# A change to a kernel

A Trainium2 kernel in Tile for eight cores. Each change is traced through the code before it is run; then its result is given, and at the end why.

## The inputs

From the reference program:

~~~python
kernel_name = 'mk_decoder_preln_d1_seqx_r2_d578eb'
~~~

The reference program's inputs, by name, type and shape, before any split over the cores:

~~~text
x: bfloat16 [8, 512, 512]
ctx_1024: bfloat16 [8, 512, 512]
L0_attn_W_attn: bfloat16 [512, 1536]
L0_attn_b_attn: bfloat16 [1536]
L0_attn_W_proj: bfloat16 [512, 512]
L0_attn_b_proj: bfloat16 [512]
L0_attn_q_gamma: bfloat16 [32]
L0_attn_q_beta: bfloat16 [32]
L0_attn_k_gamma: bfloat16 [32]
L0_attn_k_beta: bfloat16 [32]
L0_xattn_Wq: bfloat16 [512, 512]
L0_xattn_bq: bfloat16 [512]
L0_xattn_Wk: bfloat16 [512, 512]
L0_xattn_bk: bfloat16 [512]
L0_xattn_Wv: bfloat16 [512, 512]
L0_xattn_bv: bfloat16 [512]
L0_xattn_Wo: bfloat16 [512, 512]
L0_xattn_bo: bfloat16 [512]
L0_ffn_w_gate: bfloat16 [2048, 512]
L0_ffn_w_up: bfloat16 [2048, 512]
L0_ffn_w_down: bfloat16 [512, 2048]
~~~

## The kernel

This version passes the check below.

~~~python
import contextlib
import concourse.bass as bass
import concourse.tile as tile
from concourse import mybir
DT = mybir.dt
F32, BF16, FP16 = DT.float32, DT.bfloat16, DT.float16
ALU = mybir.AluOpType
AF = mybir.ActivationFunctionType
AX = mybir.AxisListType
MESH = ("core_a", "core_b", "hbm")
P, T, D, H, HD, INNER = 128, 512, 512, 16, 32, 2048
NT = T // P
NC = D // P
UH = 4
NU = NT * H // UH
UT = H // UH
NCH = 8
EPS = 1e-5
NEG = -1e30
CAUSAL = -1e9
SCALE = HD ** -0.5
GROUPS = [list(range(8))]
def input_shard_spec():
    return {
        "x": (MESH, None, None),
        "ctx_1024": (MESH, None, None),
        "L0_ffn_w_gate": (MESH, None),
        "L0_ffn_w_up": (MESH, None),
        "L0_ffn_w_down": (None, MESH),
    }
def kernel(tc, ins, outs):
    nc = tc.nc
    out = outs[0]
    V, S, G, PE = nc.vector, nc.scalar, nc.gpsimd, nc.tensor
    with contextlib.ExitStack() as es:
        cp = es.enter_context(tc.sbuf_pool(name="const", bufs=1))
        wp = es.enter_context(tc.sbuf_pool(name="work", bufs=2))
        sp = es.enter_context(tc.sbuf_pool(name="small", bufs=4))
        ps_a = es.enter_context(tc.psum_pool(name="ps_a", bufs=2))
        ps_b = es.enter_context(tc.psum_pool(name="ps_b", bufs=2))
        ps_d = es.enter_context(tc.psum_pool(name="ps_d", bufs=2))
        ps_o = es.enter_context(tc.psum_pool(name="ps_o", bufs=1))
        ps_m = es.enter_context(tc.psum_pool(name="ps_m", bufs=1))
        pro_stack = contextlib.ExitStack()
        pro = pro_stack.enter_context(tc.sbuf_pool(name="pro", bufs=1))
        wide = [False]
        turn = [0]
        def pm(shape, dtype=F32):
            if not wide[0]:
                return ps_m.tile(shape, dtype, name="m")
            turn[0] += 1
            pool, nm = ((ps_a, "a"), (ps_b, "b"), (ps_a, "a"), (ps_b, "b"), (ps_m, "m"))[turn[0] % 5]
            return pool.tile(shape, dtype, name=nm)
        x_sb = cp.tile([P, NT, D], BF16, name="x_sb")
        xr = ins["x"][0].rearrange("(t p) d -> p t d", p=P)
        nc.sync.dma_start(out=x_sb[:, 0:2], in_=xr[:, 0:2])
        wattn = pro.tile([P, NC, 3 * D], BF16, name="wattn")
        war = ins["L0_attn_W_attn"][:, :].rearrange("(c p) o -> p c o", p=P)
        for c in range(NC):
            nc.scalar.dma_start(out=wattn[:, c], in_=war[:, c])
        nc.sync.dma_start(out=x_sb[:, 2:4], in_=xr[:, 2:4])
        rvec = {}
        for n, w in (("L0_attn_b_attn", 3 * D), ("L0_attn_q_gamma", HD), ("L0_attn_q_beta", HD), ("L0_attn_k_gamma", HD),
                     ("L0_attn_k_beta", HD), ("L0_xattn_bk", D), ("L0_xattn_bv", D), ("L0_xattn_bq", D),
                     ("L0_attn_b_proj", D), ("L0_xattn_bo", D)):
            rvec[n] = cp.tile([1, w], BF16, name="row" + n)
        small = list(rvec)
        def load_rows(names):
            for n in names:
                nc.sync.dma_start(out=rvec[n][:], in_=ins[n][:].unsqueeze(0))
        load_rows(small[0:5])
        ctxT = pro.tile([P, NC, T], BF16, name="ctxT")
        nc.sync.dma_start_transpose(out=ctxT[:], in_=ins["ctx_1024"][0])
        wT = {}
        for n in ("Wk", "Wv", "Wq", "Wo"):
            wT[n] = (pro if n in ("Wk", "Wv") else cp).tile([P, NC, D], BF16, name="wT" + n)
        for n in ("Wk", "Wv"):
            nc.sync.dma_start_transpose(out=wT[n][:], in_=ins["L0_xattn_" + n][:, :])
        load_rows(small[5:])
        wproj = cp.tile([P, NC, D], BF16, name="wproj")
        nc.sync.dma_start(out=wproj[:], in_=ins["L0_attn_W_proj"][:, :].rearrange("(c p) o -> p c o", p=P))
        nc.sync.dma_start_transpose(out=wT["Wq"][:], in_=ins["L0_xattn_Wq"][:, :])
        wl = pro.tile([P, 3, 1024], BF16, name="wl")
        nc.sync.dma_start_transpose(out=wl[:, 0].rearrange("p (c o) -> p c o", c=NC), in_=ins["L0_ffn_w_gate"][:, :])
        nc.sync.dma_start_transpose(out=wl[:, 1].rearrange("p (c o) -> p c o", c=NC), in_=ins["L0_ffn_w_up"][:, :])
        nc.sync.dma_start_transpose(out=wl[:, 2].rearrange("p (c o) -> p c o", c=2), in_=ins["L0_ffn_w_down"][:, :])
        nc.sync.dma_start_transpose(out=wT["Wo"][:], in_=ins["L0_xattn_Wo"][:, :])
        def const(shape, dtype, name, value):
            t = cp.tile(shape, dtype, name=name)
            V.memset(t[:], value)
            return t
        neghalf = const([P, 1], F32, "neghalf", -0.5)
        eps_col = const([P, 1], F32, "eps_col", EPS)
        magic = const([P, 1], F32, "magic", -1536.0)
        ident = const([P, P], BF16, "ident", 0.0)
        G.affine_select(out=ident[:], in_=ident[:], compare_op=ALU.not_equal, fill=1.0, base=0, pattern=[[-1, P]], channel_multiplier=1)
        cmask = const([P, P], BF16, "cmask", 0.0)
        G.affine_select(out=cmask[:], in_=cmask[:], compare_op=ALU.is_ge, fill=CAUSAL, base=0, pattern=[[-1, P]], channel_multiplier=1)
        hmask = const([P, 4], F32, "hmask", 1.0)
        G.affine_select(out=hmask[:], in_=hmask[:], compare_op=ALU.is_ge, fill=0.0, base=0, pattern=[[-HD, 4]], channel_multiplier=1)
        G.affine_select(out=hmask[:], in_=hmask[:], compare_op=ALU.is_ge, fill=0.0, base=HD - 1, pattern=[[HD, 4]], channel_multiplier=-1)
        ones_row = const([1, P], BF16, "ones_row", 1.0)
        ones_bf = const([P, P], BF16, "ones_bf", 1.0)
        ones_f = const([P, P], F32, "ones_f", 1.0)
        blk = const([P, P], BF16, "blk", 1.0 / HD)
        V.tensor_tensor(blk[:].rearrange("p (a b) -> p a b", a=4), blk[:].rearrange("p (a b) -> p a b", a=4),
                        hmask[:].unsqueeze(2).to_broadcast([P, 4, HD]), ALU.mult)
        cen = cp.tile([P, P], BF16, name="cen")
        V.tensor_tensor(cen[:], ident[:], blk[:], ALU.subtract)
        ident16 = cp.tile([P, P], FP16, name="ident16")
        V.tensor_copy(ident16[:], ident[:])
        tgt = cp.tile([P, UH, 8], F32, name="tgt")
        for j in range(8):
            V.memset(tgt[:, :, j:j + 1], float(2 * (31 - j) - T - 1))
        def ln_stats(src):
            st = sp.tile([P, 6], F32, name="st")
            V.bn_stats(st[:], src)
            mv = sp.tile([P, 2], F32, name="mv")
            V.bn_aggr(mv[:], st[:])
            rs = sp.tile([P, 2], F32, name="rs")
            V.tensor_scalar(rs[:, 0:1], mv[:, 1:2], EPS, None, ALU.add)
            G.tensor_tensor(rs[:, 0:1], rs[:, 0:1], neghalf[:], ALU.pow)
            V.tensor_scalar(rs[:, 1:2], mv[:, 0:1], rs[:, 0:1], -1.0, ALU.mult, ALU.mult)
            return rs
        def transpose_tile(dst, src, n):
            for a in range(0, n, 4):
                pt = pm([P, 4, P], BF16)
                for c in range(4):
                    PE.transpose(pt[:, c], src[:, (a + c) * P:(a + c + 1) * P], ident[:])
                S.copy(dst[:, a:a + 4], pt[:])
        def transpose_q(dst, src, n):
            for a in range(0, n, 4):
                pt = pm([P, 4, P], FP16)
                for c in range(4):
                    PE.transpose(pt[:, c], src[:, (a + c) * P:(a + c + 1) * P], ident16[:])
                S.activation(dst[:, a:a + 4], pt[:], AF.Identity, bias=magic[:])
        wide[0] = True
        hT = pro.tile([P, NC, T], BF16, name="hT")
        for t in range(NT):
            rs = ln_stats(x_sb[:, t])
            h = wp.tile([P, D], BF16, name="h")
            S.activation(h[:], x_sb[:, t], AF.Identity, bias=rs[:, 1:2], scale=rs[:, 0:1])
            transpose_tile(hT[:, :, t * P:(t + 1) * P], h[:], NC)
        pc0 = ps_d.tile([P, 20], F32, name="d")
        def column(j, row):
            PE.matmul(pc0[:, j:j + 1], row, ones_row[0:1, 0:1], start=True, stop=True)
        for j in range(8):
            column(j, rvec["L0_attn_b_attn"][:, j * P:(j + 1) * P])
        for j, n in enumerate(("q_gamma", "q_beta", "k_gamma", "k_beta")):
            rep = cp.tile([1, 4, HD], BF16, name="rep" + n)
            V.tensor_copy(rep[:], rvec["L0_attn_" + n][:].unsqueeze(1).to_broadcast([1, 4, HD]))
            column(8 + j, rep[:].rearrange("p a b -> p (a b)"))
        for j in range(4):
            column(12 + j, rvec["L0_xattn_bk"][:, j * P:(j + 1) * P])
            column(16 + j, rvec["L0_xattn_bq"][:, j * P:(j + 1) * P])
        colf = cp.tile([P, 20], F32, name="colf")
        V.tensor_copy(colf[:], pc0[:])
        V.tensor_scalar(colf[:, 8:10], colf[:, 8:10], SCALE, None, ALU.mult)
        V.tensor_scalar(colf[:, 16:20], colf[:, 16:20], SCALE, None, ALU.mult)
        qT = cp.tile([P, 4, T], BF16, name="qT")
        kpad = cp.tile([P, H, T], BF16, name="kpad")
        for b in (0, 4, 1, 5, 2, 6, 3, 7):
            pq = pm([P, T])
            for c in range(NC):
                PE.matmul(pq[:], wattn[:, c, b * P:(b + 1) * P], hT[:, c], start=c == 0, stop=c == NC - 1)
            raw = pro.tile([P, T], BF16, name="qraw", bufs=2)
            V.tensor_scalar(raw[:], pq[:], colf[:, b:b + 1], None, ALU.add)
            pc = ps_d.tile([P, T], F32, name="d")
            PE.matmul(pc[:], cen[:], raw[:], start=True, stop=True)
            sq = pro.tile([P, T], BF16, name="sq", bufs=2)
            S.activation(sq[:], pc[:], AF.Square)
            pv = pm([P, T])
            PE.matmul(pv[:], blk[:], sq[:], start=True, stop=True)
            rstd = pro.tile([P, T], F32, name="rstd", bufs=2)
            S.activation(rstd[:], pv[:], AF.Abs_reciprocal_sqrt, bias=eps_col[:])
            j = 8 if b < 4 else 10
            qn = pro.tile([P, T], BF16, name="qn", bufs=2)
            V.scalar_tensor_tensor(qn[:], pc[:], colf[:, j:j + 1], rstd[:], ALU.mult, ALU.mult)
            if b < 4:
                V.tensor_scalar(qT[:, b], qn[:], colf[:, j + 1:j + 2], None, ALU.add)
            else:
                for r in range(4):
                    G.tensor_scalar(kpad[:, (b - 4) * 4 + r], qn[:], colf[:, j + 1:j + 2], hmask[:, r:r + 1], ALU.add, ALU.mult)
        vaug = cp.tile([P, NT, H, HD + 1], BF16, name="vaug")
        G.memset(vaug[:, :, :, HD:HD + 1], 1.0)
        for t in range(NT):
            pv = pm([P, D])
            for c in range(NC):
                PE.matmul(pv[:], hT[:, c, t * P:(t + 1) * P], wattn[:, c, 2 * D:], start=c == 0, stop=False)
            PE.matmul(pv[:], ones_row[:], rvec["L0_attn_b_attn"][:, 2 * D:], start=False, stop=True)
            S.copy(vaug[:, t, :, 0:HD], pv[:].rearrange("p (h d) -> p h d", h=H))
        xkpad = cp.tile([P, H, T], BF16, name="xkpad")
        xvaug = cp.tile([P, NT, H, HD + 1], BF16, name="xvaug")
        def context_kv():
            for b in range(4):
                pk = pm([P, T])
                for c in range(NC):
                    PE.matmul(pk[:], wT["Wk"][:, c, b * P:(b + 1) * P], ctxT[:, c], start=c == 0, stop=c == NC - 1)
                kt = pro.tile([P, T], BF16, name="qn", bufs=2)
                S.activation(kt[:], pk[:], AF.Identity, bias=colf[:, 12 + b:13 + b])
                for r in range(4):
                    V.tensor_scalar(xkpad[:, b * 4 + r], kt[:], hmask[:, r:r + 1], None, ALU.mult)
            G.memset(xvaug[:, :, :, HD:HD + 1], 1.0)
            for t in range(NT):
                pv = pm([P, D])
                for c in range(NC):
                    PE.matmul(pv[:], ctxT[:, c, t * P:(t + 1) * P], wT["Wv"][:, c], start=c == 0, stop=False)
                PE.matmul(pv[:], ones_row[:], rvec["L0_xattn_bv"][:], start=False, stop=True)
                S.copy(xvaug[:, t, :, 0:HD], pv[:].rearrange("p (h d) -> p h d", h=H))
        wscale = cp.tile([P, 9], F32, name="wscale")
        wall = cp.tile([P, 8, 3, 1024], BF16, name="wall")
        def ffn_weights():
            parts = cp.tile([P, 4], F32, name="wparts")
            V.memset(parts[:], 0.0)
            for wi in range(3):
                junk = pro.tile([P, 1024], BF16, name="junk")
                S.activation(junk[:], wl[:, wi], AF.Abs, accum_out=parts[:, wi:wi + 1])
            allp = cp.tile([P, 8, 4], F32, name="allp")
            with tc.collective(replica_groups=GROUPS, shared_outs=[allp[:]], sems=1) as cc:
                cc.remote_dma_broadcast_einops(allp[:], parts[:], remote_sem=cc.sems[0], repeat="R p f -> S p R f")
                cc.wait_inc(cc.sems[0], 16, acquire=[allp[:]])
            tot = cp.tile([P, 4], F32, name="wtot")
            V.tensor_reduce(tot[:], allp[:].rearrange("p r f -> p f r"), AX.X, ALU.add)
            pt = pm([P, 4])
            PE.matmul(pt[:, 0:3], ones_f[:], tot[:, 0:3], start=True, stop=True)
            V.tensor_scalar(wscale[:, 0:3], pt[:, 0:3], 1.0 / (D * INNER), 1e-5, ALU.mult, ALU.max)
            V.tensor_scalar(wscale[:, 3:6], wscale[:, 0:3], 0.5, None, ALU.mult)
            V.tensor_scalar(wscale[:, 6:9], wscale[:, 0:3], -0.5, None, ALU.mult)
            for wi in range(3):
                neg = pro.tile([P, 1024], BF16, name="junk")
                V.tensor_scalar(neg[:], wl[:, wi], wscale[:, 6 + wi:7 + wi], None, ALU.is_lt)
                V.scalar_tensor_tensor(wl[:, wi], wl[:, wi], wscale[:, 3 + wi:4 + wi], neg[:], ALU.is_gt, ALU.subtract)
            with tc.collective(replica_groups=GROUPS, shared_outs=[wall[:]], sems=1) as cc:
                cc.remote_dma_broadcast_einops(wall[:].rearrange("p r a b -> p r (a b)"), wl[:].rearrange("p a b -> p (a b)"),
                                               remote_sem=cc.sems[0], repeat="R p f -> S p R f")
                cc.wait_inc(cc.sems[0], 16, acquire=[wall[:]])
        x1s, xqs, x2s, osb, selfo = {}, {}, {}, {}, {}
        outr = out.rearrange("r (t p) d -> t p r d", p=P)
        obank = ps_o.tile([P, 3, UH, HD + 1], F32, name="obank")
        def normalize(o, o_ps):
            rec = sp.tile([P, UH, 1], F32, name="rec")
            V.reciprocal(rec[:], o_ps[:, :, HD:HD + 1])
            V.tensor_tensor(o, o_ps[:, :, 0:HD], rec[:].to_broadcast([P, UH, HD]), ALU.mult)
        def project(o, w, brow):
            oT = wp.tile([P, NC, P], BF16, name="oT")
            transpose_tile(oT[:], o[:].rearrange("p h d -> p (h d)"), NC)
            pp = pm([P, D])
            for c in range(NC):
                PE.matmul(pp[:], oT[:, c], w[:, c], start=c == 0, stop=False)
            PE.matmul(pp[:], ones_row[:], brow[:], start=False, stop=True)
            return pp
        def self_head(i, h):
            nk = i + 1
            if h == 0:
                selfo[i] = wp.tile([P, H, HD], BF16, name="o"), sp.tile([P, H], F32, name="mx")
            o, mx = selfo[i]
            if h % UH == 0:
                selfo["ps"] = obank[:, 0]
            s = ps_a.tile([P, T], F32, name="a")
            PE.matmul(s[:, 0:nk * P], qT[:, h // 4, i * P:nk * P], kpad[:, h, 0:nk * P], start=True, stop=False)
            PE.matmul(s[:, i * P:nk * P], ident[:], cmask[:], start=False, stop=True)
            V.tensor_reduce(mx[:, h:h + 1], s[:, 0:nk * P], AX.X, ALU.max)
            dg = wp.tile([P, P], BF16, name="dg", bufs=4)
            G.tensor_scalar(dg[:], ident[:], mx[:, h:h + 1], -1.0, ALU.mult, ALU.mult)
            st = ps_d.tile([P, 4, P], F32, name="d")
            for j in range(nk):
                PE.matmul(st[:, j], kpad[:, h, j * P:(j + 1) * P], qT[:, h // 4, i * P:nk * P], start=True, stop=False)
                PE.matmul(st[:, j], ones_bf[:], dg[:], start=False, stop=j != i)
                if j == i:
                    PE.matmul(st[:, j], cmask[:], ident[:], start=False, stop=True)
            pT = wp.tile([P, 4, P], BF16, name="pT", bufs=3)
            S.activation(pT[:, 0:nk], st[:, 0:nk], AF.Exp)
            for j in range(nk):
                PE.matmul(selfo["ps"][:, h % UH], pT[:, j], vaug[:, j, h], start=j == 0, stop=j == nk - 1)
            if h % UH == UH - 1:
                normalize(o[:, h - UH + 1:h + 1], selfo["ps"])
        def self_out(i):
            pp = project(selfo[i][0], wproj, rvec["L0_attn_b_proj"])
            x1 = wp.tile([P, D], F32, name="x1", bufs=4)
            V.tensor_tensor(x1[:], pp[:], x_sb[:, i], ALU.add)
            rs = ln_stats(x1[:])
            h2 = wp.tile([P, D], BF16, name="h")
            G.tensor_scalar(h2[:], x1[:], rs[:, 0:1], rs[:, 1:2], ALU.mult, ALU.add)
            h2T = wp.tile([P, NC, P], BF16, name="h2T")
            transpose_tile(h2T[:], h2[:], NC)
            xq = wp.tile([P, 4, P], BF16, name="xq", bufs=3)
            pq = pm([P, 4, P])
            for b in range(4):
                for c in range(NC):
                    PE.matmul(pq[:, b], wT["Wq"][:, c, b * P:(b + 1) * P], h2T[:, c], start=c == 0, stop=c == NC - 1)
            for b in range(4):
                S.activation(xq[:, b], pq[:, b], AF.Identity, bias=colf[:, 16 + b:17 + b], scale=SCALE)
            x1s[i], xqs[i] = x1, xq
        negs, y8s, thr, ops, cands, tops = {}, {}, {}, {}, {}, {}
        cnts = cp.tile([P, NU, UH], F32, name="cnts")
        def scores(pool, nm, u, k):
            h = (u % UT) * UH + k
            s = pool.tile([P, T], F32, name=nm)
            PE.matmul(s[:], xqs[u // UT][:, h // 4], xkpad[:, h], start=True, stop=True, skip_group_check=True)
            return s
        def cand(u, k):
            if k == 0:
                cands[u] = wp.tile([P, UH, NCH, 8], F32, name="cands")
                tops[u] = wp.tile([P, UH, 3, 8], F32, name="tops")
            s = scores(ps_a, "a", u, k)
            for c in range(NCH):
                V.max(cands[u][:, k, c], s[:, c * (T // NCH):(c + 1) * (T // NCH)])
            src = cands[u][:, k].rearrange("p c e -> p (c e)")
            for r in range(3):
                V.max(tops[u][:, k, r], src)
                if r < 2:
                    V.match_replace(src, tops[u][:, k, r], src, NEG)
            if k == UH - 1:
                negs[u] = wp.tile([P, UH, 3, 8], F32, name="negs", bufs=3)
                V.tensor_scalar(negs[u][:], tops[u][:], -1.0, None, ALU.mult)
        def below(u, k):
            if k == 0:
                y8s[u] = wp.tile([P, UH, 8], F32, name="y8")
            s = scores(ps_b, "b", u, k)
            sg = wp.tile([P, T], BF16, name="sgn", bufs=4)
            S.activation(sg[:], s[:], AF.Sign, bias=negs[u][:, k, 2, 7:8], accum_out=cnts[:, u, k:k + 1])
            pen = wp.tile([P, T], BF16, name="pen", bufs=4)
            G.tensor_scalar(pen[:], sg[:], 1.0, NEG, ALU.add, ALU.mult)
            PE.matmul(s[:], ident[:], pen[:], start=False, stop=True, skip_group_check=True)
            V.max(y8s[u][:, k], s[:])
            if k == UH - 1:
                oh = wp.tile([P, UH, 8], F32, name="oh")
                V.tensor_tensor(oh[:], cnts[:, u].unsqueeze(2).to_broadcast([P, UH, 8]), tgt[:], ALU.is_equal)
                V.tensor_tensor(oh[:], oh[:], y8s[u][:], ALU.mult)
                thr[u] = sp.tile([P, UH], F32, name="thr")
                V.tensor_reduce(thr[u][:], oh[:], AX.X, ALU.add)
        def attend(u, k):
            h = (u % UT) * UH + k
            i = u // UT
            if k == 0:
                ops[u] = obank[:, 1 + u % 2]
                if i not in osb:
                    osb[i] = wp.tile([P, H, HD], BF16, name="ox")
            s = scores(ps_b, "b", u, k)
            lack = wp.tile([P, T], BF16, name="sgn", bufs=4)
            S.activation(lack[:], s[:], AF.Relu, bias=thr[u][:, k:k + 1], scale=-1.0)
            pen = wp.tile([P, T], BF16, name="pen", bufs=4)
            G.tensor_scalar(pen[:], lack[:], NEG, negs[u][:, k, 0, 0:1], ALU.mult, ALU.add)
            st = ps_d.tile([P, 4, P], F32, name="d")
            for j in range(4):
                PE.matmul(st[:, j], xkpad[:, h, j * P:(j + 1) * P], xqs[i][:, h // 4], start=True, stop=False)
                PE.matmul(st[:, j], pen[:, j * P:(j + 1) * P], ident[:], start=False, stop=True)
            pT = wp.tile([P, 4, P], BF16, name="pT", bufs=3)
            S.activation(pT[:], st[:], AF.Exp)
            for j in range(4):
                PE.matmul(ops[u][:, k], pT[:, j], xvaug[:, j, h], start=j == 0, stop=j == 3)
            if k == UH - 1:
                normalize(osb[i][:, h - UH + 1:h + 1], ops[u])
        fst = {}
        def ffn_in(i):
            pp = project(osb[i], wT["Wo"], rvec["L0_xattn_bo"])
            x2 = fp.tile([P, D], F32, name="x2")
            V.tensor_tensor(x2[:], pp[:], x1s[i][:], ALU.add)
            rs = ln_stats(x2[:])
            h3 = fp.tile([P, D], F32, name="h3")
            G.tensor_scalar(h3[:], x2[:], rs[:, 0:1], rs[:, 1:2], ALU.mult, ALU.add)
            am = sp.tile([P, 4], F32, name="am")
            V.tensor_reduce(am[:, 0:1], h3[:], AX.X, ALU.max, apply_absolute_value=True)
            V.tensor_scalar(am[:, 0:1], am[:, 0:1], 1e-5, 1.0 / 127, ALU.max, ALU.mult)
            V.reciprocal(am[:, 1:2], am[:, 0:1])
            V.tensor_scalar(am[:, 2:3], wscale[:, 0:1], am[:, 0:1], 0.5, ALU.mult, ALU.mult)
            V.tensor_tensor(am[:, 3:4], wscale[:, 1:2], am[:, 0:1], ALU.mult)
            q16 = fp.tile([P, D], FP16, name="q16")
            G.tensor_scalar(q16[:], h3[:], am[:, 1:2], 1536.0, ALU.mult, ALU.add)
            qbT = fp.tile([P, NC, P], BF16, name="qbT")
            transpose_q(qbT[:], q16[:], NC)
            gu = fp.tile([P, INNER], F32, name="gu")
            fst[i] = x2, am, qbT, gu
        def ffn_gate(i, k):
            x2, am, qbT, gu = fst[i]
            pg = pm([P, 512])
            for c in range(NC):
                PE.matmul(pg[:], qbT[:, c], wall[:, 2 * k:2 * k + 2, 0, c * 256:(c + 1) * 256], start=c == 0, stop=c == NC - 1)
            th = fp.tile([P, 512], F32, name="th", bufs=2)
            S.activation(th[:], pg[:], AF.Tanh, scale=am[:, 2:3])
            sg = fp.tile([P, 512], F32, name="sg")
            V.scalar_tensor_tensor(sg[:], th[:], 1.0, pg[:], ALU.add, ALU.mult)
            pu = pm([P, 512])
            for c in range(NC):
                PE.matmul(pu[:], qbT[:, c], wall[:, 2 * k:2 * k + 2, 1, c * 256:(c + 1) * 256], start=c == 0, stop=c == NC - 1)
            V.scalar_tensor_tensor(gu[:, k * 512:(k + 1) * 512], pu[:], am[:, 3:4], sg[:], ALU.mult, ALU.mult)
        def ffn_out(i):
            x2, am, qbT, gu = fst[i]
            am2 = sp.tile([P, 5], F32, name="am2")
            V.tensor_reduce(am2[:, 0:1], gu[:], AX.X, ALU.max, apply_absolute_value=True)
            V.tensor_scalar(am2[:, 0:1], am2[:, 0:1], am[:, 2:3], 1e-5, ALU.mult, ALU.max)
            V.tensor_scalar(am2[:, 0:1], am2[:, 0:1], 1.0 / 127, None, ALU.mult)
            V.reciprocal(am2[:, 1:2], am2[:, 0:1])
            V.tensor_tensor(am2[:, 3:4], am2[:, 1:2], am[:, 2:3], ALU.mult)
            V.tensor_tensor(am2[:, 2:3], wscale[:, 2:3], am2[:, 0:1], ALU.mult)
            g16 = fp.tile([P, INNER], FP16, name="g16")
            V.tensor_scalar(g16[:], gu[:], am2[:, 3:4], 1536.0, ALU.mult, ALU.add)
            gqT = fp.tile([P, 16, P], BF16, name="gqT")
            transpose_q(gqT[:], g16[:], 16)
            pd = pm([P, D])
            for c in range(16):
                PE.matmul(pd[:], gqT[:, c], wall[:, c // 2, 2, (c % 2) * 512:(c % 2) * 512 + 512], start=c == 0, stop=c == 15)
            x3 = wp.tile([P, D], BF16, name="x3")
            V.scalar_tensor_tensor(x3[:], pd[:], am2[:, 2:3], x2[:], ALU.mult, ALU.add)
            gath = fp.tile([P, 8, D], BF16, name="gath")
            with tc.collective(replica_groups=GROUPS, shared_outs=[gath[:]], sems=1) as cc:
                cc.remote_dma_broadcast_einops(gath[:], x3[:], remote_sem=cc.sems[0], repeat="R p f -> S p R f")
                cc.wait_inc(cc.sems[0], 16, acquire=[gath[:]])
            nc.sync.dma_start(out=outr[i], in_=gath[:])
        for h in range(H):
            self_head(0, h)
        self_out(0)
        context_kv()
        ffn_weights()
        wide[0] = False
        pro_stack.close()
        fp = es.enter_context(tc.sbuf_pool(name="ffn", bufs=1))
        for step in range(-1, NU + 1):
            si, sq_ = (step + 1) // UT + 1, (step + 1) % UT
            for k in range(UH):
                if 0 <= step < NU:
                    below(step, k)
                if step + 1 < NU:
                    cand(step + 1, k)
                if step - 1 >= 0:
                    attend(step - 1, k)
                if si < NT:
                    self_head(si, sq_ * UH + k)
            if si < NT and sq_ == UT - 1:
                self_out(si)
            fi, fq = (step - 1) // UT, (step - 1) % UT
            if step >= 1 and fq == UT - 1:
                if step == NU:
                    wide[0] = True
                    ffn_in(fi)
                    for k in range(4):
                        ffn_gate(fi, k)
                    ffn_out(fi)
                else:
                    ffn_in(fi)
            elif step >= UT + 1:
                fi -= 1
                if fq < 2:
                    ffn_gate(fi, 2 * fq)
                    ffn_gate(fi, 2 * fq + 1)
                else:
                    ffn_out(fi)
~~~

## The check

Each version is built for the chip and then run in the instruction-level simulator with its race detector on. The run must end, and the outputs must be finite and agree with the reference within bounds. A version can fail by a data race, a semaphore race, a deadlock, NaN or inf, wrong values, a read of memory that it has not written, or a refusal by the build. The simulator fills memory that was never written with NaN and refuses most reads of bytes that still belong to an earlier tile. Tile gives a tile its slot at its first write; tiles of one tag take their slots in the order in which the code first writes them, while other ready work may be reordered; a deadlock over slots is found when the kernel is built. The race detector takes semaphore waits and drains, with what follows from them, as order. Queue order serves between TensorE's matmuls and transposes, except in the row-tile case below; on another engine it does not order a compute instruction's write after an earlier compute instruction's read, whatever the distance. It also counts as data races, when nothing orders them, two engines on one PSUM bank and 32-partition quadrant, reads included; two matmuls from different row tiles of one tiling mode into one bank and quadrant; and two Pool instructions in which different Q7 cores both read or both write the same 16 partitions, the cores being counted from each operand's start partition. A wait on an engine's compute instruction covers its earlier compute instructions. Most reads of SBUF or PSUM bytes last written under another tensor's name are refused, padding included.

## Change 1, to the kernel above

~~~diff
--- before.py
+++ after.py
@@ -36,11 +36,12 @@
         cp = es.enter_context(tc.sbuf_pool(name="const", bufs=1))
         wp = es.enter_context(tc.sbuf_pool(name="work", bufs=2))
         sp = es.enter_context(tc.sbuf_pool(name="small", bufs=4))
-        ps_a = es.enter_context(tc.psum_pool(name="ps_a", bufs=2))
-        ps_b = es.enter_context(tc.psum_pool(name="ps_b", bufs=2))
+        ps_a = es.enter_context(tc.psum_pool(name="ps_a", bufs=1))
+        ps_b = es.enter_context(tc.psum_pool(name="ps_b", bufs=1))
+        ps_e = es.enter_context(tc.psum_pool(name="ps_e", bufs=1))
         ps_d = es.enter_context(tc.psum_pool(name="ps_d", bufs=2))
         ps_o = es.enter_context(tc.psum_pool(name="ps_o", bufs=1))
-        ps_m = es.enter_context(tc.psum_pool(name="ps_m", bufs=1))
+        ps_m = es.enter_context(tc.psum_pool(name="ps_m", bufs=2))
         pro_stack = contextlib.ExitStack()
         pro = pro_stack.enter_context(tc.sbuf_pool(name="pro", bufs=1))
         wide = [False]
@@ -49,7 +50,7 @@
             if not wide[0]:
                 return ps_m.tile(shape, dtype, name="m")
             turn[0] += 1
-            pool, nm = ((ps_a, "a"), (ps_b, "b"), (ps_a, "a"), (ps_b, "b"), (ps_m, "m"))[turn[0] % 5]
+            pool, nm = ((ps_a, "a"), (ps_b, "b"), (ps_m, "m"), (ps_e, "e"), (ps_m, "m"))[turn[0] % 5]
             return pool.tile(shape, dtype, name=nm)
         x_sb = cp.tile([P, NT, D], BF16, name="x_sb")
         xr = ins["x"][0].rearrange("(t p) d -> p t d", p=P)
@@ -241,124 +242,163 @@
             rec = sp.tile([P, UH, 1], F32, name="rec")
             V.reciprocal(rec[:], o_ps[:, :, HD:HD + 1])
             V.tensor_tensor(o, o_ps[:, :, 0:HD], rec[:].to_broadcast([P, UH, HD]), ALU.mult)
-        def project(o, w, brow):
-            oT = wp.tile([P, NC, P], BF16, name="oT")
-            transpose_tile(oT[:], o[:].rearrange("p h d -> p (h d)"), NC)
+        ov = {}
+        def out_transpose(key, o):
+            ov[key] = wp.tile([P, NC, P], BF16, name="oT")
+            transpose_tile(ov[key][:], o[:].rearrange("p h d -> p (h d)"), NC)
+        def out_project(key, w, brow):
             pp = pm([P, D])
             for c in range(NC):
-                PE.matmul(pp[:], oT[:, c], w[:, c], start=c == 0, stop=False)
+                PE.matmul(pp[:], ov[key][:, c], w[:, c], start=c == 0, stop=False)
             PE.matmul(pp[:], ones_row[:], brow[:], start=False, stop=True)
-            return pp
-        def self_head(i, h):
+            ov[key] = pp
+        def ln_mean_var(src):
+            st = sp.tile([P, 6], F32, name="st")
+            V.bn_stats(st[:], src)
+            mv = sp.tile([P, 2], F32, name="mv")
+            V.bn_aggr(mv[:], st[:])
+            rs = sp.tile([P, 2], F32, name="rs")
+            V.tensor_scalar(rs[:, 0:1], mv[:, 1:2], EPS, None, ALU.add)
+            G.tensor_tensor(rs[:, 0:1], rs[:, 0:1], neghalf[:], ALU.pow)
+            return mv, rs
+        def ln_apply(dst, src, mv, rs):
+            V.tensor_scalar(rs[:, 1:2], mv[:, 0:1], rs[:, 0:1], -1.0, ALU.mult, ALU.mult)
+            G.tensor_scalar(dst, src, rs[:, 0:1], rs[:, 1:2], ALU.mult, ALU.add)
+        sv = {}
+        def self_max(i, h):
             nk = i + 1
             if h == 0:
                 selfo[i] = wp.tile([P, H, HD], BF16, name="o"), sp.tile([P, H], F32, name="mx")
-            o, mx = selfo[i]
-            if h % UH == 0:
-                selfo["ps"] = obank[:, 0]
-            s = ps_a.tile([P, T], F32, name="a")
+            mx = selfo[i][1]
+            s = ps_e.tile([P, T], F32, name="e")
             PE.matmul(s[:, 0:nk * P], qT[:, h // 4, i * P:nk * P], kpad[:, h, 0:nk * P], start=True, stop=False)
             PE.matmul(s[:, i * P:nk * P], ident[:], cmask[:], start=False, stop=True)
             V.tensor_reduce(mx[:, h:h + 1], s[:, 0:nk * P], AX.X, ALU.max)
             dg = wp.tile([P, P], BF16, name="dg", bufs=4)
             G.tensor_scalar(dg[:], ident[:], mx[:, h:h + 1], -1.0, ALU.mult, ALU.mult)
+            sv[i, h] = dg
+        def self_exp(i, h):
+            nk = i + 1
+            dg = sv[i, h]
             st = ps_d.tile([P, 4, P], F32, name="d")
             for j in range(nk):
                 PE.matmul(st[:, j], kpad[:, h, j * P:(j + 1) * P], qT[:, h // 4, i * P:nk * P], start=True, stop=False)
                 PE.matmul(st[:, j], ones_bf[:], dg[:], start=False, stop=j != i)
                 if j == i:
                     PE.matmul(st[:, j], cmask[:], ident[:], start=False, stop=True)
-            pT = wp.tile([P, 4, P], BF16, name="pT", bufs=3)
+            pT = wp.tile([P, 4, P], BF16, name="pTs", bufs=3)
             S.activation(pT[:, 0:nk], st[:, 0:nk], AF.Exp)
-            for j in range(nk):
-                PE.matmul(selfo["ps"][:, h % UH], pT[:, j], vaug[:, j, h], start=j == 0, stop=j == nk - 1)
+            sv[i, h] = pT
+        def self_pv(i, h):
+            pT = sv.pop((i, h))
+            for j in range(i + 1):
+                PE.matmul(obank[:, 0, h % UH], pT[:, j], vaug[:, j, h], start=j == 0, stop=j == i)
+        def self_norm(i, h):
             if h % UH == UH - 1:
-                normalize(o[:, h - UH + 1:h + 1], selfo["ps"])
-        def self_out(i):
-            pp = project(selfo[i][0], wproj, rvec["L0_attn_b_proj"])
+                normalize(selfo[i][0][:, h - UH + 1:h + 1], obank[:, 0])
+        def self_ln(i):
             x1 = wp.tile([P, D], F32, name="x1", bufs=4)
-            V.tensor_tensor(x1[:], pp[:], x_sb[:, i], ALU.add)
-            rs = ln_stats(x1[:])
+            V.tensor_tensor(x1[:], ov["s", i][:], x_sb[:, i], ALU.add)
+            x1s[i] = x1
+            sv[i] = ln_mean_var(x1[:])
+        def self_ln2(i):
             h2 = wp.tile([P, D], BF16, name="h")
-            G.tensor_scalar(h2[:], x1[:], rs[:, 0:1], rs[:, 1:2], ALU.mult, ALU.add)
+            ln_apply(h2[:], x1s[i][:], *sv[i])
+            sv[i] = h2
+        def self_ln3(i):
             h2T = wp.tile([P, NC, P], BF16, name="h2T")
-            transpose_tile(h2T[:], h2[:], NC)
+            transpose_tile(h2T[:], sv[i][:], NC)
+            sv[i] = h2T
+        def self_q(i):
             xq = wp.tile([P, 4, P], BF16, name="xq", bufs=3)
             pq = pm([P, 4, P])
             for b in range(4):
                 for c in range(NC):
-                    PE.matmul(pq[:, b], wT["Wq"][:, c, b * P:(b + 1) * P], h2T[:, c], start=c == 0, stop=c == NC - 1)
+                    PE.matmul(pq[:, b], wT["Wq"][:, c, b * P:(b + 1) * P], sv[i][:, c], start=c == 0, stop=c == NC - 1)
             for b in range(4):
                 S.activation(xq[:, b], pq[:, b], AF.Identity, bias=colf[:, 16 + b:17 + b], scale=SCALE)
-            x1s[i], xqs[i] = x1, xq
-        negs, y8s, thr, ops, cands, tops = {}, {}, {}, {}, {}, {}
-        cnts = cp.tile([P, NU, UH], F32, name="cnts")
-        def scores(pool, nm, u, k):
-            h = (u % UT) * UH + k
+            xqs[i] = xq
+        def self_steps(i):
+            return [lambda: out_transpose(("s", i), selfo[i][0]), lambda: out_project(("s", i), wproj, rvec["L0_attn_b_proj"]),
+                    lambda: self_ln(i), lambda: self_ln2(i), lambda: self_ln3(i), lambda: self_q(i)]
+        negs, y8s, thr, cands, tops, cv = {}, {}, {}, {}, {}, {}
+        cnts = cp.tile([P, NT * H], F32, name="cnts")
+        def scores(pool, nm, n):
             s = pool.tile([P, T], F32, name=nm)
-            PE.matmul(s[:], xqs[u // UT][:, h // 4], xkpad[:, h], start=True, stop=True, skip_group_check=True)
-            return s
-        def cand(u, k):
+            PE.matmul(s[:], xqs[n // H][:, n % H // 4], xkpad[:, n % H], start=True, stop=True, skip_group_check=True)
+            cv[nm, n] = s
+        def cand(n):
+            u, k = n // UH, n % UH
             if k == 0:
-                cands[u] = wp.tile([P, UH, NCH, 8], F32, name="cands")
-                tops[u] = wp.tile([P, UH, 3, 8], F32, name="tops")
-            s = scores(ps_a, "a", u, k)
+                tops[u] = fp.tile([P, UH, 3, 8], F32, name="tops", bufs=2)
+            cd = fp.tile([P, NCH * 8], F32, name="cands", bufs=3)
+            s = cv.pop(("a", n))
             for c in range(NCH):
-                V.max(cands[u][:, k, c], s[:, c * (T // NCH):(c + 1) * (T // NCH)])
-            src = cands[u][:, k].rearrange("p c e -> p (c e)")
+                V.max(cd[:, c * 8:(c + 1) * 8], s[:, c * (T // NCH):(c + 1) * (T // NCH)])
             for r in range(3):
-                V.max(tops[u][:, k, r], src)
+                V.max(tops[u][:, k, r], cd[:])
                 if r < 2:
-                    V.match_replace(src, tops[u][:, k, r], src, NEG)
+                    V.match_replace(cd[:], tops[u][:, k, r], cd[:], NEG)
             if k == UH - 1:
-                negs[u] = wp.tile([P, UH, 3, 8], F32, name="negs", bufs=3)
+                negs[u] = fp.tile([P, UH, 3, 8], F32, name="negs", bufs=4)
                 V.tensor_scalar(negs[u][:], tops[u][:], -1.0, None, ALU.mult)
-        def below(u, k):
+        def below_sign(n):
+            sg = fp.tile([P, T], BF16, name="sgn", bufs=3)
+            S.activation(sg[:], cv["b", n][:], AF.Sign, bias=negs[n // UH][:, n % UH, 2, 7:8], accum_out=cnts[:, n:n + 1])
+            pen = fp.tile([P, T], BF16, name="pen", bufs=3)
+            G.tensor_scalar(pen[:], sg[:], 1.0, NEG, ALU.add, ALU.mult)
+            cv["pen", n] = pen
+        def below_mask(n):
+            PE.matmul(cv["b", n][:], ident[:], cv.pop(("pen", n))[:], start=False, stop=True, skip_group_check=True)
+        def below_max(n):
+            u, k = n // UH, n % UH
             if k == 0:
-                y8s[u] = wp.tile([P, UH, 8], F32, name="y8")
-            s = scores(ps_b, "b", u, k)
-            sg = wp.tile([P, T], BF16, name="sgn", bufs=4)
-            S.activation(sg[:], s[:], AF.Sign, bias=negs[u][:, k, 2, 7:8], accum_out=cnts[:, u, k:k + 1])
-            pen = wp.tile([P, T], BF16, name="pen", bufs=4)
-            G.tensor_scalar(pen[:], sg[:], 1.0, NEG, ALU.add, ALU.mult)
-            PE.matmul(s[:], ident[:], pen[:], start=False, stop=True, skip_group_check=True)
-            V.max(y8s[u][:, k], s[:])
+                y8s[u] = fp.tile([P, UH, 8], F32, name="y8", bufs=2)
+            V.max(y8s[u][:, k], cv.pop(("b", n))[:])
             if k == UH - 1:
                 oh = wp.tile([P, UH, 8], F32, name="oh")
-                V.tensor_tensor(oh[:], cnts[:, u].unsqueeze(2).to_broadcast([P, UH, 8]), tgt[:], ALU.is_equal)
+                V.tensor_tensor(oh[:], cnts[:, u * UH:(u + 1) * UH].unsqueeze(2).to_broadcast([P, UH, 8]), tgt[:], ALU.is_equal)
                 V.tensor_tensor(oh[:], oh[:], y8s[u][:], ALU.mult)
                 thr[u] = sp.tile([P, UH], F32, name="thr")
                 V.tensor_reduce(thr[u][:], oh[:], AX.X, ALU.add)
-        def attend(u, k):
-            h = (u % UT) * UH + k
-            i = u // UT
-            if k == 0:
-                ops[u] = obank[:, 1 + u % 2]
-                if i not in osb:
-                    osb[i] = wp.tile([P, H, HD], BF16, name="ox")
-            s = scores(ps_b, "b", u, k)
-            lack = wp.tile([P, T], BF16, name="sgn", bufs=4)
-            S.activation(lack[:], s[:], AF.Relu, bias=thr[u][:, k:k + 1], scale=-1.0)
-            pen = wp.tile([P, T], BF16, name="pen", bufs=4)
+        def attend_mask(n):
+            u, k = n // UH, n % UH
+            lack = fp.tile([P, T], BF16, name="lack", bufs=3)
+            S.activation(lack[:], cv.pop(("e", n))[:], AF.Relu, bias=thr[u][:, k:k + 1], scale=-1.0)
+            pen = fp.tile([P, T], BF16, name="pen2", bufs=3)
             G.tensor_scalar(pen[:], lack[:], NEG, negs[u][:, k, 0, 0:1], ALU.mult, ALU.add)
+            cv["pen2", n] = pen
+        def attend_exp(n):
+            h = n % H
+            pen = cv.pop(("pen2", n))
             st = ps_d.tile([P, 4, P], F32, name="d")
             for j in range(4):
-                PE.matmul(st[:, j], xkpad[:, h, j * P:(j + 1) * P], xqs[i][:, h // 4], start=True, stop=False)
+                PE.matmul(st[:, j], xkpad[:, h, j * P:(j + 1) * P], xqs[n // H][:, h // 4], start=True, stop=False)
                 PE.matmul(st[:, j], pen[:, j * P:(j + 1) * P], ident[:], start=False, stop=True)
-            pT = wp.tile([P, 4, P], BF16, name="pT", bufs=3)
+            pT = fp.tile([P, 4, P], BF16, name="pT", bufs=3)
             S.activation(pT[:], st[:], AF.Exp)
+            cv["pT", n] = pT
+        def attend_pv(n):
+            pT = cv.pop(("pT", n))
             for j in range(4):
-                PE.matmul(ops[u][:, k], pT[:, j], xvaug[:, j, h], start=j == 0, stop=j == 3)
-            if k == UH - 1:
-                normalize(osb[i][:, h - UH + 1:h + 1], ops[u])
+                PE.matmul(obank[:, 1 + n // UH % 2, n % UH], pT[:, j], xvaug[:, j, n % H], start=j == 0, stop=j == 3)
+        def attend_norm(n):
+            i, h = n // H, n % H
+            if h == 0:
+                osb[i] = wp.tile([P, H, HD], BF16, name="ox")
+            if n % UH == UH - 1:
+                normalize(osb[i][:, h - UH + 1:h + 1], obank[:, 1 + n // UH % 2])
         fst = {}
-        def ffn_in(i):
-            pp = project(osb[i], wT["Wo"], rvec["L0_xattn_bo"])
-            x2 = fp.tile([P, D], F32, name="x2")
-            V.tensor_tensor(x2[:], pp[:], x1s[i][:], ALU.add)
-            rs = ln_stats(x2[:])
+        def ffn_ln(i):
+            x2 = fp.tile([P, D], F32, name="x2", bufs=2)
+            V.tensor_tensor(x2[:], ov["x", i][:], x1s[i][:], ALU.add)
+            fst[i] = [x2, ln_mean_var(x2[:])]
+        def ffn_ln2(i):
             h3 = fp.tile([P, D], F32, name="h3")
-            G.tensor_scalar(h3[:], x2[:], rs[:, 0:1], rs[:, 1:2], ALU.mult, ALU.add)
+            ln_apply(h3[:], fst[i][0][:], *fst[i][1])
+            fst[i][1] = h3
+        def ffn_quant(i):
+            h3 = fst[i][1]
             am = sp.tile([P, 4], F32, name="am")
             V.tensor_reduce(am[:, 0:1], h3[:], AX.X, ALU.max, apply_absolute_value=True)
             V.tensor_scalar(am[:, 0:1], am[:, 0:1], 1e-5, 1.0 / 127, ALU.max, ALU.mult)
@@ -367,27 +407,37 @@
             V.tensor_tensor(am[:, 3:4], wscale[:, 1:2], am[:, 0:1], ALU.mult)
             q16 = fp.tile([P, D], FP16, name="q16")
             G.tensor_scalar(q16[:], h3[:], am[:, 1:2], 1536.0, ALU.mult, ALU.add)
+            fst[i][1] = am
+            fst[i].append(q16)
+        def ffn_transpose(i):
             qbT = fp.tile([P, NC, P], BF16, name="qbT")
-            transpose_q(qbT[:], q16[:], NC)
-            gu = fp.tile([P, INNER], F32, name="gu")
-            fst[i] = x2, am, qbT, gu
-        def ffn_gate(i, k):
-            x2, am, qbT, gu = fst[i]
+            transpose_q(qbT[:], fst[i][2][:], NC)
+            fst[i][2] = qbT
+            fst[i].append(fp.tile([P, INNER], F32, name="gu"))
+            fst[i].append(sp.tile([P, 4], F32, name="gmax"))
+        def ffn_mm(i, k):
+            am, qbT = fst[i][1:3]
             pg = pm([P, 512])
             for c in range(NC):
                 PE.matmul(pg[:], qbT[:, c], wall[:, 2 * k:2 * k + 2, 0, c * 256:(c + 1) * 256], start=c == 0, stop=c == NC - 1)
-            th = fp.tile([P, 512], F32, name="th", bufs=2)
+            th = fp.tile([P, 512], F32, name="th")
             S.activation(th[:], pg[:], AF.Tanh, scale=am[:, 2:3])
-            sg = fp.tile([P, 512], F32, name="sg")
-            V.scalar_tensor_tensor(sg[:], th[:], 1.0, pg[:], ALU.add, ALU.mult)
             pu = pm([P, 512])
             for c in range(NC):
                 PE.matmul(pu[:], qbT[:, c], wall[:, 2 * k:2 * k + 2, 1, c * 256:(c + 1) * 256], start=c == 0, stop=c == NC - 1)
-            V.scalar_tensor_tensor(gu[:, k * 512:(k + 1) * 512], pu[:], am[:, 3:4], sg[:], ALU.mult, ALU.mult)
-        def ffn_out(i):
-            x2, am, qbT, gu = fst[i]
+            fst[i, k] = pg, th, pu
+        def ffn_glu(i, k):
+            pg, th, pu = fst.pop((i, k))
+            am, gu, gmax = fst[i][1], fst[i][3], fst[i][4]
+            sl = gu[:, k * 512:(k + 1) * 512]
+            sg = fp.tile([P, 512], F32, name="sg")
+            V.scalar_tensor_tensor(sg[:], th[:], 1.0, pg[:], ALU.add, ALU.mult)
+            V.scalar_tensor_tensor(sl, pu[:], am[:, 3:4], sg[:], ALU.mult, ALU.mult)
+            V.tensor_reduce(gmax[:, k:k + 1], sl, AX.X, ALU.max, apply_absolute_value=True)
+        def ffn_quant2(i):
+            am, gu, gmax = fst[i][1], fst[i][3], fst[i][4]
             am2 = sp.tile([P, 5], F32, name="am2")
-            V.tensor_reduce(am2[:, 0:1], gu[:], AX.X, ALU.max, apply_absolute_value=True)
+            V.tensor_reduce(am2[:, 0:1], gmax[:], AX.X, ALU.max)
             V.tensor_scalar(am2[:, 0:1], am2[:, 0:1], am[:, 2:3], 1e-5, ALU.mult, ALU.max)
             V.tensor_scalar(am2[:, 0:1], am2[:, 0:1], 1.0 / 127, None, ALU.mult)
             V.reciprocal(am2[:, 1:2], am2[:, 0:1])
@@ -395,53 +445,86 @@
             V.tensor_tensor(am2[:, 2:3], wscale[:, 2:3], am2[:, 0:1], ALU.mult)
             g16 = fp.tile([P, INNER], FP16, name="g16")
             V.tensor_scalar(g16[:], gu[:], am2[:, 3:4], 1536.0, ALU.mult, ALU.add)
-            gqT = fp.tile([P, 16, P], BF16, name="gqT")
-            transpose_q(gqT[:], g16[:], 16)
-            pd = pm([P, D])
-            for c in range(16):
+            fst[i][1] = am2
+            fst[i][2] = g16
+            fst[i][3] = fp.tile([P, 16, P], BF16, name="gqT")
+        def ffn_transpose2(i, a):
+            transpose_q(fst[i][3][:, a:a + 8], fst[i][2][:, a * P:(a + 8) * P], 8)
+        def ffn_down(i, a):
+            if a == 0:
+                fst[i][4] = pm([P, D])
+            pd, gqT = fst[i][4], fst[i][3]
+            for c in range(a, a + 8):
                 PE.matmul(pd[:], gqT[:, c], wall[:, c // 2, 2, (c % 2) * 512:(c % 2) * 512 + 512], start=c == 0, stop=c == 15)
+        def ffn_res(i):
             x3 = wp.tile([P, D], BF16, name="x3")
-            V.scalar_tensor_tensor(x3[:], pd[:], am2[:, 2:3], x2[:], ALU.mult, ALU.add)
+            V.scalar_tensor_tensor(x3[:], fst[i][4][:], fst[i][1][:, 2:3], fst[i][0][:], ALU.mult, ALU.add)
+            fst[i] = x3
+        def ffn_gather(i):
             gath = fp.tile([P, 8, D], BF16, name="gath")
             with tc.collective(replica_groups=GROUPS, shared_outs=[gath[:]], sems=1) as cc:
-                cc.remote_dma_broadcast_einops(gath[:], x3[:], remote_sem=cc.sems[0], repeat="R p f -> S p R f")
+                cc.remote_dma_broadcast_einops(gath[:], fst[i][:], remote_sem=cc.sems[0], repeat="R p f -> S p R f")
                 cc.wait_inc(cc.sems[0], 16, acquire=[gath[:]])
             nc.sync.dma_start(out=outr[i], in_=gath[:])
+        def ffn_steps(i):
+            r = [(0, 50, lambda: out_transpose(("x", i), osb[i])), (1, 50, lambda: out_project(("x", i), wT["Wo"], rvec["L0_xattn_bo"])),
+                 (2, 35, lambda: ffn_ln(i)), (3, 35, lambda: ffn_ln2(i)), (4, 35, lambda: ffn_quant(i)), (5, 50, lambda: ffn_transpose(i))]
+            for k in range(4):
+                r.append((6 + k, 50, lambda k=k: ffn_mm(i, k)))
+                r.append((7 + k, 35, lambda k=k: ffn_glu(i, k)))
+            r += [(11, 35, lambda: ffn_quant2(i)), (12, 50, lambda: ffn_transpose2(i, 0)), (13, 50, lambda: ffn_transpose2(i, 8)),
+                  (14, 50, lambda: ffn_down(i, 0)), (15, 50, lambda: ffn_down(i, 8)), (16, 35, lambda: ffn_res(i)), (17, 60, lambda: ffn_gather(i))]
+            return r
         for h in range(H):
-            self_head(0, h)
-        self_out(0)
+            self_max(0, h)
+            self_exp(0, h)
+            self_pv(0, h)
+            self_norm(0, h)
+        for f in self_steps(0):
+            f()
         context_kv()
         ffn_weights()
         wide[0] = False
         pro_stack.close()
         fp = es.enter_context(tc.sbuf_pool(name="ffn", bufs=1))
-        for step in range(-1, NU + 1):
-            si, sq_ = (step + 1) // UT + 1, (step + 1) % UT
-            for k in range(UH):
-                if 0 <= step < NU:
-                    below(step, k)
-                if step + 1 < NU:
-                    cand(step + 1, k)
-                if step - 1 >= 0:
-                    attend(step - 1, k)
-                if si < NT:
-                    self_head(si, sq_ * UH + k)
-            if si < NT and sq_ == UT - 1:
-                self_out(si)
-            fi, fq = (step - 1) // UT, (step - 1) % UT
-            if step >= 1 and fq == UT - 1:
-                if step == NU:
-                    wide[0] = True
-                    ffn_in(fi)
-                    for k in range(4):
-                        ffn_gate(fi, k)
-                    ffn_out(fi)
-                else:
-                    ffn_in(fi)
-            elif step >= UT + 1:
-                fi -= 1
-                if fq < 2:
-                    ffn_gate(fi, 2 * fq)
-                    ffn_gate(fi, 2 * fq + 1)
-                else:
-                    ffn_out(fi)
+        N = NT * H
+        LB, LA = 4, 9
+        NS = N + LA + 3
+        ev = [[] for _ in range(NS + 40)]
+        def at(slot, order, f):
+            ev[slot].append((order, len(ev[slot]), f))
+        scores(ps_a, "a", 0)
+        for n in range(N):
+            if n + 1 < N:
+                at(n, 46, lambda n=n: scores(ps_a, "a", n + 1))
+            at(n, 20, lambda n=n: cand(n))
+            at(n + LB, 32, lambda n=n: scores(ps_b, "b", n))
+            at(n + LB, 33, lambda n=n: below_sign(n))
+            at(n + LB + 1, 10, lambda n=n: below_mask(n))
+            at(n + LB + 1, 11, lambda n=n: below_max(n))
+            at(n + LA, 14, lambda n=n: scores(ps_e, "e", n))
+            at(n + LA, 15, lambda n=n: attend_mask(n))
+            at(n + LA + 1, 30, lambda n=n: attend_exp(n))
+            at(n + LA + 2, 44, lambda n=n: attend_pv(n))
+            at(n + LA + 2, 48, lambda n=n: attend_norm(n))
+        start = {}
+        for h in range(H):
+            start[1, h], start[2, h], start[3, h] = h // 3, 6 + h, 22 + h
+        for (i, h), t in start.items():
+            at(t, 36, lambda i=i, h=h: self_max(i, h))
+            at(t + 1, 40, lambda i=i, h=h: self_exp(i, h))
+            at(t + 2, 45, lambda i=i, h=h: self_pv(i, h))
+            at(t + 2, 49, lambda i=i, h=h: self_norm(i, h))
+            if h == H - 1:
+                for j, f in enumerate(self_steps(i)):
+                    at(t + 3 + j, 35 if j in (2, 3) else 51, f)
+        for i in range(NT - 1):
+            for t, order, f in ffn_steps(i):
+                at(min(H * i + H - 1 + LA + 3 + t, NS - 1), order, f)
+        with tc.manual_schedule(engines={mybir.EngineType.PE, mybir.EngineType.Activation, mybir.EngineType.DVE, mybir.EngineType.Pool}):
+            for slot in range(NS):
+                for order, _, f in sorted(ev[slot], key=lambda e: e[:2]):
+                    f()
+        wide[0] = True
+        for _, _, f in ffn_steps(NT - 1):
+            f()
~~~

### Trace

1. The diff, in order.
 - Pools: `ps_a` and `ps_b` go from 2 buffers to 1, `ps_e` is new with 1, `ps_m` goes from 1 to 2. `ps_d` stays at 2 and `ps_o` at 1.
 - `pm`: the wide rotation becomes a, b, m, e, m.
 - `project` splits into `out_transpose` and `out_project`; `ln_stats` gains the split form `ln_mean_var` / `ln_apply`.
 - `self_head` becomes `self_max` (tag e, `dg` bufs=4), `self_exp` (tag d, new tag `pTs` bufs=3), `self_pv` and `self_norm` (`obank[:, 0]`).
 - `self_out` becomes six steps.
 - `cand`, `below` and `attend` become per-head stages; `cands`, `tops`, `negs`, `y8`, `sgn`, `pen`, `lack`, `pen2` and `pT` move to pool `fp`.
 - The ffn functions become 18 time steps with `gmax` and a `x2` of two buffers.
 - The driver loop becomes an event table run under `tc.manual_schedule` for PE, Activation, DVE and Pool.

2. PSUM space: 1+1+1+2+1+2 = 8 banks. `obank` is 3*4*33*4 = 1584 bytes, one bank. The Trainium skill's PSUM page gives 8 banks of 2 KiB per partition, so the pools fit exactly.

3. SBUF space, since `fp` grows.
 - `const`: wall 49152, kpad and xkpad 32768, vaug and xvaug 8448, x_sb and qT 8192, wproj/Wq/Wo 12288, rows 8448, reps 1024, and small constants about 3400. The sum is about 123720 bytes.
 - `work`: h, o, oT, h2T, ox and x3 at 2048 each are 12288; x1 8192, xq 3072, dg 1024, pTs 3072, oh 256. The sum is 27904.
 - `ffn`: tops, cands, negs and y8 are 768+768+1536+256 = 3328; sgn, pen, lack, pen2 and pT are 15360; x2 4096, h3 2048, q16 1024, qbT 1024, gu 8192, th 2048, sg 2048, g16 4096, gqT 4096, gath 8192 are 36864. The sum is 55552.
 - `small` is about 1.25 KiB. The total is about 208,400 bytes against about 212,800. It fits, and `pro` at about 46 KiB was smaller than `fp`.

4. Tag a, one bank. `scores(ps_a, "a", 0)` precedes the loop. In slot n, `cand(n)` has order 20 and the write of score n+1 has order 46. Each tile is fully read before the next is written, so one bank is enough.

5. Tag b, one bank. Score n is written in slot n+4 at order 32 and read by Sign at 33; in slot n+5 the mask matmul is at 10 and `V.max` at 11, ahead of score n+1 at 32. The second matmul has `start=False` on bits set by the first, so it adds. The dependencies run PE, ACT, Pool, PE, DVE, all through tile accesses. Closed.

6. Tag e, one bank. In slot n+9, score and Relu are at 14 and 15; `self_max` is at 36 and its reduce follows its matmuls. With three `self_max` calls in slot 0, each reuse waits only for a DVE reduce that is earlier in program order. Closed.

7. Tag m, two banks, where step sequences overlap. Ffn row 0 starts in slot 27. In slot 28, `pp` is live and self row 2's transpose takes the other bank; `ffn_ln` frees `pp` in slot 29 at 35. In slots 33 to 36, `pg` and `pu` take both and `ffn_glu` at 35 frees them before the next `ffn_mm` at 50. In slot 41, `pd` (order 50) and self row 3's `pp` (51) fill both; `self_ln` frees one in slot 42 and `ffn_res` the other in slot 43, before the transpose in slot 44. Closed.

8. Values that cross units. `thr[u]` is complete after `below_max(4u+3)` in slot 4u+8, and `attend_mask(4u)` runs in slot 4u+9. `negs` with four buffers: unit u is written in slot 4u+3 and last read in slot 4u+12 at order 15, while unit u+4 is first written in slot 4u+19. No conflict appears.

9. `dg`, four buffers. `start[1, h] = h // 3` gives heads 0, 1, 2 slot 0 and heads 3, 4, 5 slot 1. In slot 1, `self_max` of 3, 4, 5 (order 36) precedes `self_exp` of 0, 1, 2 (order 40), so six `dg` tiles are wanted. Can the queues still drain? Pool waits at `dg` of head 4 for PE to read `dg` of head 0. PE's matmuls before that read are `self_max` 4 and 5, which need only DVE reduces of bank e. PE reaches `self_exp(1, 0)` and Pool continues. Per engine this drains.

10. `pTs`, three buffers, with tag d, two banks. Slot 1 runs `self_exp` for heads 0, 1, 2: their three `pTs` tiles occupy all three slots. Their reader is `self_pv` at `at(t + 2, 45, ...)`, hence slot 2, order 45. But `self_exp` of heads 3, 4, 5 is at `at(t + 1, 40, ...)`, also slot 2, order 40. All order-40 events come before all order-45 ones under `sorted(ev[slot], key=lambda e: e[:2])`.

11. Trip through slot 2 by queue.
 - PE writes `st` of head 3 and `st` of head 4, filling both banks of tag d.
 - ACT reaches `S.activation(pT[:, 0:nk], st[:, 0:nk], AF.Exp)` of head 3. Its output is a fourth `pTs` tile, and none is free until `self_pv(1, 0)` has read the first.
 - PE next holds `st` of head 5. It needs a bank of d, released only by the Exp of head 3.
 - `self_pv(1, 0)` stands behind `st` of head 5 in PE's order.
 So PE waits for ACT's Exp, that Exp waits for PE's `self_pv(1, 0)`, and that matmul is behind the waiting one.

12. Does anything open the circle? The row-0 heads ran before the loop and have released their tiles. The attend stage has its own tag `pT` and does not start until slot 9, so tag d has no other holder. Tag order prevents head 5's `st` from passing the earlier ones, and it has no third bank. Reordering `self_pv` ahead would open it, but PE and Activation are both named in `tc.manual_schedule(engines=...)`, whose evident purpose is to hold those engines to the written order. Its internals are not printed. Were the hold across all engines together, step 9 would already block at `dg` of head 4.

13. Other rows: rows 2 and 3 have one head per slot, so at most two `pTs` tiles are wanted at order 40, and they close. The operands of new instructions are ordinary: Pool touches only SBUF, and each DVE op has at most one PSUM tensor input.

14. Weighing: spaces, banks a, b, e and m, and values all close. The one circle is row 1 at three heads per slot, in slot 2, over three `pTs` slots and two d banks. It does not depend on timing if program order is kept per engine, and it is met while the build assigns slots. The forecast is a deadlock; the remaining doubt is whether the manual schedule really fixes PE's order.

Verdict before the run: it deadlocks (chance of passing: 13 in 100).

### Result

The version deadlocked.

~~~text
concourse.bass_interp.DeadlockException: Deadlock detected!
Tile pTs_1026 (needed by I-1027, InstActivation from kernel.py::290) is waiting for a slot of tag 'pTs' (without tag= or offset=, a tile's tag is its name) of pool 'work' (bufs=3); all of that tag's slots are held by pTs_968, pTs_976, pTs_984.
Tile d_1036 (needed by I-1037, InstMatmult from kernel.py::285) is waiting for a slot of tag 'd' (without tag= or offset=, a tile's tag is its name) of pool 'ps_d' (bufs=2); all of that tag's slots are held by d_1020, d_1028.
If the tiles on a line above must be live at the same time, raise bufs= for their tag or give some of them another tag.
Core 0, ins I-1035, InstActivation from kernel.py::290 deadlocked waiting for instruction I-1027, InstActivation from kernel.py::290 to start in instruction I-1035
Core 0, ins I-1038, InstMatmult from kernel.py::286 deadlocked waiting for instruction I-1037, InstMatmult from kernel.py::285 to start in instruction I-1038
Core 0, ins I-1039, InstMatmult from kernel.py::285 deadlocked waiting for instruction I-1038, InstMatmult from kernel.py::286 to start in instruction I-1039
Core 0, ins I-1040, InstMatmult from kernel.py::286 deadlocked waiting for instruction I-1039, InstMatmult from kernel.py::285 to start in instruction I-1040
Core 0, ins I-1040, InstMatmult from kernel.py::286 deadlocked waiting for instruction I-1038, InstMatmult from kernel.py::286 to start in instruction I-1040
Core 0, ins I-1041, InstMatmult from kernel.py::288 deadlocked waiting for instruction I-1040, InstMatmult from kernel.py::286 to start in instruction I-1041
Core 0, ins I-1041, InstMatmult from kernel.py::288 deadlocked waiting for instruction I-1038, InstMatmult from kernel.py::286 to start in instruction I-1041
Core 0, ins I-1043, InstActivation from kernel.py::290 deadlocked waiting for instruction I-1041, InstMatmult from kernel.py::288 to complete in instruction I-1043
[cut]
~~~

## Trying a fix

Steps 10 and 11: `pTs_1026` waits behind `pTs_968`, `pTs_976`, `pTs_984`, and `d_1036` behind `d_1020`, `d_1028`. A repair puts `self_pv` before `self_exp`. The same grouping lets head 4 overwrite `obank[:, 0, 0]` before head 3's `self_norm`, so both take order 38.

~~~diff
--- before.py
+++ after.py
@@ -514,6 +514,6 @@
             at(t, 36, lambda i=i, h=h: self_max(i, h))
             at(t + 1, 40, lambda i=i, h=h: self_exp(i, h))
-            at(t + 2, 45, lambda i=i, h=h: self_pv(i, h))
-            at(t + 2, 49, lambda i=i, h=h: self_norm(i, h))
+            at(t + 2, 38, lambda i=i, h=h: self_pv(i, h))
+            at(t + 2, 38, lambda i=i, h=h: self_norm(i, h))
             if h == H - 1:
                 for j, f in enumerate(self_steps(i)):
~~~

In slot 2 the products of heads 0, 1 and 2 now free three `pTs` slots before the Exps of heads 3, 4 and 5. Equal orders keep insertion order, so slot 3 runs head 3's product, the normalize, then head 4's product. Space is unchanged. PE gains a wait for DVE, whose earlier reductions need only earlier matmuls. The untested remainder is later slots, and collectives under the manual schedule. Chance of passing: 77 in 100.

The patched version passed the check.

The run confirms that the tag circle is gone and that the values agree with order 38 for both calls; it ran only in the check, not on a chip. Neither changed line was tested alone. The patch cures the fault and keeps the split stages. It gives up the room in which a slot's `self_exp` matmuls could run ahead of its `self_pv`. Four `pTs` buffers, with `self_norm` at order 45, are another place to mend, not run.

## Why change 1 failed

The deciding rule is the message's: a tile waits until a slot of its tag is free. The circle closes when the read that frees the slot stands later in an engine's held order than a matmul that waits for that tile's Exp. In the earlier kernel each `self_head` read its `pT` before the next head began.

A second rule covers `obank[:, 0]`, which is one tile for all units and has no slots to wait for. Accesses keep the order in which the code makes them, so a norm called after the next unit's products reads those products. In the earlier kernel `normalize` came inside the unit's last `self_head`.

On a chip. The build stops while the instructions are being ordered, so no program exists and nothing reaches a chip.

The trace in hindsight. The forecast was right. Steps 10 and 11 decided it; the message names the same tags, holders and blocked matmul. It settles step 12's guess about `tc.manual_schedule`: ordering got past `dg` of head 4.

Step 14 is false in "values all close". In slot 3 the order-45 calls `self_pv(1, 4)` and `self_pv(1, 5)` write `obank[:, 0, 0]` and `obank[:, 0, 1]` before `self_norm(1, 3)` at order 49 reads heads 0 to 3 there. In slot 4 `self_pv(1, 8)` likewise precedes `self_norm(1, 7)`. Wrong values would likely follow (not run). The patched version lacks this, since each norm now directly follows its own `self_pv`.

To carry over. When a loop is split into stages placed by slot and order, count for each tag how many tiles are written before the stage that reads the oldest, at the largest number of items per slot. A count above `bufs` deadlocks when each read that would free a slot is held behind work that waits for the waiting tile's write: so it was for `pTs`, while the six `dg` tiles over four slots drained. For a shared accumulator that is read only after its last item, see that this read comes before the next unit's first write to the same bytes.
